# A change to a kernel

A Trainium2 kernel in raw Bass. Each change is traced through the code before it is run; then its result is given, and at the end why.

## The inputs

From the reference program:

~~~python
kernel_name = 'mk_decoder_preln_d4_seqx_r8_e74a7a'
~~~

The reference program's inputs, by name, type and shape:

~~~text
x: float32 [4, 512, 128]
ctx_1024: float32 [4, 32, 128]
mask_BxSxS2_bk0: bool [4, 512, 32]
mask_SxS2_ik1: int32 [512, 32]
L0_attn_ln1_g: float32 [128]
L0_attn_ln1_b: float32 [128]
L0_attn_wq: float32 [128, 128]
L0_attn_wk: float32 [128, 128]
L0_attn_wv: float32 [128, 128]
L0_attn_wo: float32 [128, 128]
L0_attn_ln2_g: float32 [128]
L0_attn_ln2_b: float32 [128]
L0_attn_w1: float32 [128, 512]
L0_attn_w2: float32 [512, 128]
L0_xattn_Wq: float32 [128, 128]
L0_xattn_Wkv: float32 [128, 256]
L0_xattn_Wproj: float32 [128, 128]
L0_xattn_bproj: float32 [128]
L0_ffn_gate_w: float32 [128, 8]
L0_ffn_gate_b: float32 [8]
L0_ffn_w1: float32 [8, 128, 1024]
L0_ffn_b1: float32 [8, 1024]
L0_ffn_w2: float32 [8, 512, 128]
L0_ffn_b2: float32 [8, 128]
L1_attn_rms_weight: float32 [128]
L1_attn_w_A: float32 [128, 128]
L1_attn_b_A: float32 [128]
L1_attn_w_x: float32 [128, 128]
L1_attn_w_sidegate: float32 [128, 128]
L1_attn_w_output: float32 [128, 128]
L1_attn_w_o: float32 [128, 128]
L1_xattn_Wq: float32 [128, 128]
L1_xattn_Wk: float32 [128, 128]
L1_xattn_Wv: float32 [128, 128]
L1_ffn_norm1_w: float32 [128]
L1_ffn_w1: float32 [512, 128]
L1_ffn_act_scale: float32 [1]
L1_ffn_act_bias: float32 [1]
L1_ffn_norm2_w: float32 [512]
L1_ffn_w2: float32 [128, 512]
L2_attn_qkv_w: float32 [3072, 128]
L2_attn_z_w: float32 [1024, 128]
L2_attn_b_w: float32 [8, 128]
L2_attn_a_w: float32 [8, 128]
L2_attn_conv_w: float32 [3072, 1, 4]
L2_attn_dt_bias: float32 [8]
L2_attn_A_log: float32 [8]
L2_attn_norm_w: float32 [128]
L2_attn_out_w: float32 [128, 1024]
L2_xattn_Wq: float32 [128, 128]
L2_xattn_bq: float32 [128]
L2_xattn_Wk: float32 [128, 128]
L2_xattn_bk: float32 [128]
L2_xattn_Wv: float32 [128, 128]
L2_xattn_bv: float32 [128]
L2_xattn_Wo: float32 [128, 128]
L2_xattn_bo: float32 [128]
L2_ffn_gate_w: float32 [64, 128]
L2_ffn_w_gate: float32 [64, 96, 128]
L2_ffn_w_up: float32 [64, 96, 128]
L2_ffn_w_down: float32 [64, 128, 96]
L3_attn_Wq: float32 [128, 128]
L3_attn_bq: float32 [128]
L3_attn_Wk: float32 [128, 128]
L3_attn_bk: float32 [128]
L3_attn_Wv: float32 [128, 128]
L3_attn_bv: float32 [128]
L3_attn_Wo: float32 [128, 128]
L3_attn_bo: float32 [128]
L3_attn_gamma: float32 [128]
L3_attn_beta: float32 [128]
L3_xattn_Wq: float32 [128, 128]
L3_xattn_bq: float32 [128]
L3_xattn_Wk: float32 [128, 128]
L3_xattn_bk: float32 [128]
L3_xattn_Wv: float32 [128, 128]
L3_xattn_bv: float32 [128]
L3_xattn_Wo: float32 [128, 128]
L3_xattn_bo: float32 [128]
L3_ffn_Wm: float32 [1536, 128]
L3_ffn_Wp: float32 [128, 1536]
L3_ffn_Wc1: float32 [32, 128]
L3_ffn_Wc2: float32 [1536, 32]
~~~

## The kernel

This version passes the check below. Parts that the changes do not touch are left out, as marked.

~~~python
import itertools
from contextlib import ExitStack, contextmanager
import numpy as np
import concourse.bass as bass
from concourse import mybir
ALU = mybir.AluOpType
ACT = mybir.ActivationFunctionType
AX = mybir.AxisListType
F32 = mybir.dt.float32
F32R = mybir.dt.float32r
BF16 = mybir.dt.bfloat16
I32 = mybir.dt.int32
B, S, D, M = 4, 512, 128, 32
T = B * S
P = 128
NT, TB = T // P, S // P
# ... lines 17 to 23 stand in the diff
    pass
def zero(nc):
    nc.clear_and_free_semaphores(counted)
    nc.all_engine_barrier()
    counted.clear()
@contextmanager
def stage(nc, names):
    sems = {n: nc.alloc_semaphore(f"{n}_{nc.next_id()}") for n in names.split()}
    with nc.Block() as block:
        yield block, sems
    counted.extend(sems.values())
    if len(counted) > 80:
        zero(nc)
def after(eng, sem, n):
    if n > 0:
        eng.wait_ge(sem, n)
class Chain:
    def __init__(self, eng, sem):
        self.eng, self.sem, self.n = eng, sem, 0
    def __call__(self, ins):
        self.n += 1
        ins.then_inc(self.sem, 1)
        self.eng.wait_ge(self.sem, self.n)
def sl(i, n=S):
    return slice(i * n, (i + 1) * n)
def norm(nc, k, src, dst, eps, inner=None, scaled=None, onto=None):
    with ExitStack() as mem, stage(nc, "centred squared var ln inv used ratio ln2 inv2 chain") as (block, s):
        sb = lambda n, w: mem.enter_context(nc.sbuf_tensor(f"{n}_{nc.next_id()}", [P, w], F32))
        sq, rs = sb("sq", 2 * S), sb("rs", 2 * S)
        tt = sb("tt", 2 * S) if inner else None
        xc, var = k.ps[0:4], k.ps[4:8]
        @block.tensor
        def _(pe):
            for b in range(B + 1):
                if b < B:
                    nc.tensor.matmul(xc[b][:, :], k.w["centre"], src[:, sl(b)], start=True, stop=True).then_inc(s["centred"], 1)
                if b:
                    pe.wait_ge(s["squared"], b)
                    nc.tensor.matmul(var[b - 1][:, :], k.mean, sq[:, sl((b - 1) % 2)], start=True, stop=True).then_inc(s["var"], 1)
        @block.scalar
        def _(act):
            nc.scalar.preload_act_table_set(LN_EXP)
            for b in range(B + 1):
                if b < B:
                    act.wait_ge(s["centred"], b + 1)
                    after(act, s["var"], b - 1)
                    nc.scalar.activation(sq[:, sl(b % 2)], xc[b][:, :], ACT.Square).then_inc(s["squared"], 1)
                if b:
                    c = b - 1
                    r = rs[:, sl(c % 2)]
                    act.wait_ge(s["var"], c + 1)
                    after(act, s["used"], c - 1)
                    nc.scalar.activation(r, var[c][:, :], ACT.Ln, bias=k.eps[eps]).then_inc(s["ln"], 1)
                    act.wait_ge(s["ln"], c + 1)
                    nc.scalar.activation(r, r, ACT.Exp, scale=-0.5).then_inc(s["inv"], 1)
                    if inner:
                        t = tt[:, sl(c % 2)]
                        act.wait_ge(s["ratio"], c + 1)
                        nc.scalar.activation(t, t, ACT.Ln, bias=k.eps[inner[0]]).then_inc(s["ln2"], 1)
                        act.wait_ge(s["ln2"], c + 1)
                        nc.scalar.activation(t, t, ACT.Exp, scale=-0.5).then_inc(s["inv2"], 1)
        @block.vector
        def _(dve):
            link = Chain(dve, s["chain"])
            for c in range(B):
                r, t = rs[:, sl(c % 2)], tt[:, sl(c % 2)] if inner else None
                dve.wait_ge(s["inv"], c + 1)
                if scaled:
                    link(nc.vector.scalar_tensor_tensor(out=r, in0=xc[c][:, :], scalar=scaled[0], in1=r, op0=ALU.mult, op1=ALU.mult))
                    if onto is None:
                        out = nc.vector.tensor_scalar(dst[:, sl(c)], r, scaled[1], None, ALU.add)
                    else:
                        out = nc.vector.scalar_tensor_tensor(out=onto[:, sl(c)], in0=r, scalar=scaled[1], in1=onto[:, sl(c)], op0=ALU.add, op1=ALU.add)
# ... lines 97 to 262 left out
def l0_lookup_mlp(nc, k, res, y, x):
    C = 4
    N = B * C
    names = "centred squared var ln inv h_ready added up rounded limited grid act down done chain"
    with ExitStack() as mem, stage(nc, names) as (block, s):
# ... lines 268 to 277 left out
        def _(pe):
# ... lines 279 to 295 left out
            for i in range(N + 4):
                if i < N:
# ... lines 298 to 310 left out
        def _(act):
# ... lines 312 to 331 left out
            for i in range(N + 1):
                if i < N:
# ... lines 334 to 344 left out
        def _(dve):
# ... lines 346 to 355 left out
            for i in range(N + 1):
                if i < N:
# ... lines 358 to 366 left out
                if i < N:
# ... lines 368 to 374 left out
def project(nc, k, jobs):
    with stage(nc, "product copied") as (block, s):
# ... lines 377 to 379 left out
        def _(pe):
            for i, (w, src, dst, bias, scale, c) in enumerate(steps):
# ... lines 382 to 384 left out
        def _(dve):
            for i, (w, src, dst, bias, scale, c) in enumerate(steps):
# ... lines 387 to 389 left out
def cross_attention(nc, k, x, y, q, pre, names, biased, mask=None, terms=(), spare=False):
# ... lines 391 to 393 left out
    sems = ("repeated k_ps k_added k_spread v_ps v_added v_spread consts zeroed masked centred squared var ln inv y_ready q_ps q_ready "
            "looked most turned m_ready scored exps sums values log rec normed proj done")
    with ExitStack() as mem, stage(nc, sems) as (block, s):
# ... lines 397 to 417 left out
        def _(pe):
# ... lines 419 to 436 left out
            def look(b):
# ... lines 438 to 450 left out
                for n, e in enumerate(put):
# ... lines 452 to 478 left out
            def add_up(b):
# ... lines 480 to 490 left out
                mm.then_inc(s["values"], 1)
# ... lines 492 to 518 left out
        def _(act):
# ... lines 520 to 546 left out
            for j in range(B + 1):
                if j < B:
                    act.wait_ge(s["scored"], j + 1)
                    after(act, s["values"], j - 1)
# ... lines 551 to 561 left out
        def _(dve):
# ... lines 563 to 582 left out
            def normalise(b):
                dve.wait_ge(s["rec"], b + 1)
                dve.wait_ge(s["values"], b + 1)
# ... lines 586 to 589 left out
                nc.vector.scalar_tensor_tensor(out=x[:, sl(b)], in0=out, scalar=bo, in1=x[:, sl(b)], op0=ALU.add, op1=ALU.add).then_inc(s["done"], 1)
            nc.vector.tensor_copy(crep[:, :].rearrange("p (b r m) -> p b r m", b=B, r=G),
                                  k.ctx.rearrange("p (b m) -> p b m", b=B).unsqueeze(2).broadcast_to([P, B, G, M])).then_inc(s["repeated"], 1)
            keys = seen[0][:, 0:P]
            dve.wait_ge(s["k_ps"], 1)
            if biased:
                keys = p[0][:, 0:P]
                nc.vector.tensor_scalar(keys, seen[0][:, 0:P], k.w[pre + "bk"], None, ALU.add).then_inc(s["k_added"], 1)
                dve.wait_ge(s["k_added"], 1)
            nc.vector.tensor_tensor(kbig[:, :].rearrange("p (b h m) -> p b h m", b=B, h=G),
                                    keys.rearrange("p (b m) -> p b m", b=B).unsqueeze(2).broadcast_to([P, B, G, M]), own, ALU.mult).then_inc(s["k_spread"], 1)
            for e, term in zip(put, terms):
                nc.vector.tensor_scalar(e[:, :].rearrange("p (h m) -> p h m", h=G), ident.unsqueeze(1).broadcast_to([P, G, M]),
                                        term, None, ALU.mult).then_inc(s["consts"], 1)
            if biased:
                nc.vector.tensor_scalar(qbias[:, :], k.w[pre + "bq"], scale, None, ALU.mult).then_inc(s["consts"], 1)
            else:
                nc.vector.tensor_copy(own4[:, :].rearrange("p (h d) -> p h d", h=G), ident[:, 0:G].unsqueeze(2).broadcast_to([P, G, HD])).then_inc(s["consts"], 1)
            scaled(0)
            nc.vector.tensor_scalar(minus[:, :].rearrange("p (h m) -> p h m", h=G), ident[:, 0:G].unsqueeze(2).broadcast_to([P, G, M]),
                                    -1.0, None, ALU.mult).then_inc(s["consts"], 1)
            vals = seen[1]
            dve.wait_ge(s["v_ps"], 1)
            if biased:
                vals = p[1][:, 0:S]
                nc.vector.tensor_tensor(vals.rearrange("p (b e) -> p b e", b=B), seen[1].rearrange("p (b e) -> p b e", b=B),
                                        k.w[pre + "bv"].unsqueeze(1).broadcast_to([P, B, P]), ALU.add).then_inc(s["v_added"], 1)
                dve.wait_ge(s["v_added"], 1)
            nc.vector.tensor_tensor(vbig[:, :].rearrange("p (n e) -> p n e", e=M), vals.rearrange("p (n e) -> p n e", e=M),
                                    pick.unsqueeze(1).broadcast_to([P, B * G, M]), ALU.mult).then_inc(s["v_spread"], 1)
            for i in range(1, B + 1):
                if i < B:
                    scaled(i)
                maximum(i - 1)
            for j in range(1, B + 2):
                if j >= 2:
                    finish(j - 2)
                if j <= B:
                    normalise(j - 1)
            dve.wait_ge(s["done"], B)
def load_big(nc, k, name):
    with nc.Block() as block:
        @block.sync
        def _(sp):
            sp.dma_start(k.big[:, 0:k.ap[name].shape[1]], k.ap[name]).then_inc(k.big_loaded, 16)
def layer1(nc, k, x, y, a):
    cross_attention(nc, k, x, y, a, "L0_xattn_", ("Wq", "Wk", "Wv", "Wproj"), False, mask=k.mask0, terms=(-2.0 ** 100,), spare=True)
def layer7(nc, k, x, y, a):
    cross_attention(nc, k, x, y, a, "L2_xattn_", ("Wq", "Wk", "Wv", "Wo"), True, mask=k.mask2, terms=(2.0 ** 93, -2.0 ** 93, -80.0))
def layer10(nc, k, x, y, a):
    load_big(nc, k, "big3")
    cross_attention(nc, k, x, y, a, "L3_xattn_", ("Wq", "Wk", "Wv", "Wo"), True)
def split_weights(nc, k, pool, s, wh, wl, J, pairs, loaded, slots):
    pool.wait_ge(k.big_loaded, loaded)
    for m in range(pairs * J):
        j = m % J
        src = k.big[:, 0:3 * J * P].rearrange("p (w j e) -> p w j e", w=3, j=J)[:, :, j, :]
        high, low = (t[:, (m % slots) * 3 * P:][:, 0:3 * P].rearrange("p (w e) -> p w e", w=3) for t in (wh, wl))
        after(pool, s["down"], 2 * (m - slots + 1))
        nc.gpsimd.tensor_copy(high, src).then_inc(s["w_high"], 1)
        pool.wait_ge(s["w_high"], m + 1)
        nc.gpsimd.tensor_tensor(low, src, high.bitcast(F32), ALU.subtract).then_inc(s["w_low"], 1)
def three(nc, out, w_, data, cur, start, stop):
    (dh, dl), (ph, pl) = data, w_
    nc.tensor.matmul(out, pl, dh[:, cur], start=start, stop=False)
    nc.tensor.matmul(out, ph, dl[:, cur], start=False, stop=False)
    return nc.tensor.matmul(out, ph, dh[:, cur], start=False, stop=stop)
def layer2(nc, k, x, y, a):
    G, C, SLOTS, FOUR, W_COLS = 8, 4, 4, 4, 12 * P + 8
    blocks = [[TB * b + i for b in group for i in range(TB)] for group in EXPERT_GROUPS]
    limits = [(len(bs) * 2 * P + G * (P - 1)) // P for bs in blocks]
    firsts = [sum(limits[:g]) for g in range(len(EXPERT_GROUPS) + 1)]
# ... lines 662 to 668 stand in the diff
    rows_in, rows_out = k.sorted_rows, [nc.dram_tensor(f"results_{nc.next_id()}", (n * P, D), F32).ap() for n in limits]
    with ExitStack() as mem, stage(nc, names) as (block, s):
        sb = lambda n, w_, dt=F32: mem.enter_context(nc.sbuf_tensor(f"{n}_{nc.next_id()}", [P, w_], dt))
        cg, sq, var, b2, w8t = sb("cg", G), sb("sq", 2 * S), sb("var", NT), sb("b2", P), sb("w8t", T)
        lg, d, rank, w8, mx, tot = (sb(n, c) for n, c in (("lg", NT * G), ("d", NT * G), ("rank", NT * G), ("w8", NT * G), ("mx", NT), ("tot", NT)))
        gt, eq, sel, at = sb("gt", NB * G * G), sb("eq", NB * G * G), sb("sel", 2 * NB * G), sb("at", NB * G)
        oh = [sb("oh", (len(bs) + 1) * G) for bs in blocks]
        full, need, shift, base = sb("full", G * NB), sb("need", G), sb("shift", G * G), sb("base", G)
        whole, number, passed, expert = sb("whole", NB + max(limits), I32), sb("number", NB + max(limits)), sb("passed", max(limits) * G), sb("expert", max(limits))
        where, spot, first_row, share = sb("where", 2 * NT, I32), sb("spot", 2 * NT), sb("first_row", N, I32), sb("share", 2 * NT)
        xt, out, o = sb("xt", 2 * S), sb("out", 4 * P), sb("o", 2 * S)
        tile = lambda n: k.big[:, sl(n, P)]
        ring = lambda n: k.big[:, N * P + n % SLOTS * W_COLS:][:, 0:W_COLS]
        found = lambda t, i: k.big[:, N * P + SLOTS * W_COLS + (t * 2 + i) * P:][:, 0:P]
        sg, h = (lambda n, c: a[:, n % 2 * S + c * P:][:, 0:P]), (lambda n, c: a[:, 2 * S + n % 2 * S + c * P:][:, 0:P])
        xc, small, spots = k.ps[0:B], (k.ps[4], k.ps[7]), k.ps[5:7]
        gate_bank, up_bank, down_bank = (lambda n: k.ps[2 * (n % 2)]), (lambda n: k.ps[2 * (n % 2) + 1]), (lambda n: k.ps[5 + n % 2][:, 0:P])
        by8 = lambda m: m.rearrange("p (t e) -> p t e", e=G)
        mine = lambda m, g, w_=G: m[:, blocks[g][0] * w_:(blocks[g][-1] + 1) * w_]
        @block.sync
        def _(sp):
            def fetch(n):
                g = group_of(n)
                sp.wait_ge(s["mapped"], g + 1)
                after(sp, s["down"], n - SLOTS + 1)
                row = sp.value_load(first_row[0:1, n:n + 1], min_val=0, max_val=(G - 1) * P)
                sp.dma_start(ring(n), k.ap["experts"][bass.ds(row, P), :]).then_inc(s[f"w_{n % SLOTS}"], 16)
            def bring(g):
                sp.wait_ge(s[f"scattered_{g}"], 16 * 2 * len(blocks[g]))
                for lo, hi, loaded in ((0, FOUR, "x_first"), (FOUR, limits[0], "x_in_0")) if g == 0 else ((0, limits[g], f"x_in_{g}"),):
                    dst = k.big[:, (firsts[g] + lo) * P:(firsts[g] + hi) * P].rearrange("p (n d) -> p n d", d=D)
                    sp.dma_start(dst, rows_in[g][lo * P:hi * P, :].rearrange("(n p) d -> p n d", p=P)).then_inc(s[loaded], 16)
            sp.dma_start(b2[0:G, :], k.ap["expert_bias"]).then_inc(s["bias_in"], 16)
            sp.wait_ge(k.cleared, 16 * len(EXPERT_GROUPS))
            for n in range(SLOTS - 1):
                fetch(n)
            bring(0)
            fetch(SLOTS - 1)
            for n in range(N):
                if n == 10 and len(EXPERT_GROUPS) > 1:
                    bring(1)
                if n + SLOTS < N:
                    fetch(n + SLOTS)
                g = group_of(n)
                sp.wait_ge(s["evicted"], n + 1)
                sp.dma_start(rows_out[g][sl(n - firsts[g], P), :], out[:, sl(n % 4, P)]).then_inc(s[f"stored_{n % 4}"], 16)
        @block.gpsimd
        def _(pool):
            nc.gpsimd.iota(whole[:, 0:NB], pattern=[[P, NB]], base=0, channel_multiplier=0).then_inc(s["counted"], 1)
            nc.gpsimd.iota(whole[:, NB:], pattern=[[1, max(limits)]], base=0, channel_multiplier=0).then_inc(s["counted"], 1)
            pool.wait_ge(s["counted"], 2)
            nc.gpsimd.tensor_copy(number[:, :], whole[:, :]).then_inc(s["numbered"], 1)
            for bs, m in zip(blocks, oh):
                nc.gpsimd.memset(m[:, len(bs) * G:], 0.0).then_inc(s["zeroed"], 1)
            pool.wait_ge(k.cleared, 16 * len(EXPERT_GROUPS))
            for g, bs in enumerate(blocks):
                pool.wait_ge(s["placed"], g + 1)
                for t in bs:
                    pool.wait_ge(s["normed"], t // TB + 1)
                    for i in range(2):
                        nc.gpsimd.indirect_dma_start(out=rows_in[g], out_offset=bass.IndirectOffsetOnAxis(where[:, i * NT + t:][:, 0:1], 0), in_=y[:, sl(t, P)], in_offset=None).then_inc(s[f"scattered_{g}"], 16)
            for g, bs in enumerate(blocks):
                for slot in range(4):
                    pool.wait_ge(s[f"stored_{slot}"], 16 * len(range(slot, firsts[g + 1], 4)))
                for t in bs:
                    for i in range(2):
                        nc.gpsimd.indirect_dma_start(out=found(t, i), out_offset=None, in_=rows_out[g], in_offset=bass.IndirectOffsetOnAxis(where[:, i * NT + t:][:, 0:1], 0)).then_inc(s[f"got_{t // TB}"], 16)
        @block.tensor
        def _(pe):
            def centre(b):
                for i in range(TB):
                    mm = nc.tensor.matmul(xc[b][:, sl(i, P)], x[:, sl(TB * b + i, P)], k.w["centre"], start=True, stop=True)
                mm.then_inc(s["centred"], 1)
            def score(g):
                pe.wait_ge(s["cg_ready"], 1)
                for t in blocks[g]:
                    mm = nc.tensor.matmul(small[g][:, sl(t, G)], x[:, sl(t, P)], cg[:, :], start=True, stop=True)
                mm.then_inc(s["logits"], 1)
            def place(g):
                n = len(blocks[g])
                pe.wait_ge(s["zeroed"], g + 1)
                pe.wait_ge(s["chosen"], g + 1)
                nc.tensor.matmul(spots[g][:, 0:(n + 1) * G], k.w["key_later"], oh[g][:, :], start=True, stop=False)
                for i in range(n):
                    later = oh[g][:, sl(i, G)].unsqueeze(1).broadcast_to([P, n - i, G])
                    mm = nc.tensor.matmul(by8(spots[g][:, (i + 1) * G:(n + 1) * G]), k.ones, later, start=False, stop=i == n - 1)
                mm.then_inc(s["positions"], 1)
            def turn(q):
                after(pe, s["laid"], q)
                for n in range(FOUR * q, min(FOUR * q + FOUR, N)):
                    pe.wait_ge(s["x_first" if n < FOUR else f"x_in_{group_of(n)}"], 16)
                    mm = nc.tensor.transpose(k.ps[4][:, sl(n % FOUR, P)], tile(n), k.ident)
                mm.then_inc(s["turned"], 1)
            def inner(n):
                q = n // FOUR
                pe.wait_ge(s["laid"], q + 1)
                pe.wait_ge(s[f"w_{n % SLOTS}"], 16 * (n // SLOTS + 1))
                rows = xt[:, q % 2 * S + n % FOUR * P:][:, 0:P]
                after(pe, s["silu"], C * (n - 1))
                for c in range(C):
                    mm = nc.tensor.matmul(gate_bank(n)[:, sl(c, P)], ring(n)[:, sl(c, P)], rows, start=True, stop=True)
                mm.then_inc(s["gate"], 1)
                after(pe, s["hidden"], C * (n - 1))
                for c in range(C):
                    mm = nc.tensor.matmul(up_bank(n)[:, sl(c, P)], ring(n)[:, sl(C + c, P)], rows, start=True, stop=True)
                mm.then_inc(s["up"], 1)
            def down(n):
                pe.wait_ge(s["hidden"], C * (n + 1))
                after(pe, s["evicted"], n - 1)
                for c in range(C):
                    mm = nc.tensor.matmul(down_bank(n), h(n, c), ring(n)[:, sl(2 * C + c, P)], start=c == 0, stop=c == C - 1)
                mm.then_inc(s["down"], 1)
            def flip(b):
                pe.wait_ge(s["weighed"], [b in group for group in EXPERT_GROUPS].index(True) + 1)
                after(pe, s["flat"], b)
                for i in range(TB):
                    mm = nc.tensor.transpose(k.ps[7][0:G, sl(i, P)], w8[:, sl(TB * b + i, G)], k.ident)
                mm.then_inc(s["flipped"], 1)
            def join(b):
                pe.wait_ge(s["mixed"], b + 1)
                pe.wait_ge(s["flat"], B)
                pe.wait_ge(s["bias_in"], 16)
                after(pe, s["done"], b)
                nc.tensor.matmul(k.ps[7], b2[0:G, :], w8t[0:G, sl(b)], start=True, stop=False)
                for i in range(TB):
                    mm = nc.tensor.matmul(k.ps[7][:, sl(i, P)], o[:, b % 2 * S + i * P:][:, 0:P], k.ident, start=False, stop=i == TB - 1)
                mm.then_inc(s["joined"], 1)
            nc.tensor.matmul(k.ps[7][:, 0:G], k.w["centre"], k.w["L0_ffn_gate_w"], start=True, stop=True).then_inc(s["folded"], 1)
            for g, group in enumerate(EXPERT_GROUPS):
                for b in group:
                    centre(b)
                score(g)
            for g in range(len(EXPERT_GROUPS)):
                place(g)
            pe.wait_ge(s["placed"], len(EXPERT_GROUPS))
            pe.wait_ge(s["normed"], B)
            turn(0)
            for n in range(N + 1):
                if n % FOUR == 1 and n // FOUR + 1 < turns:
                    turn(n // FOUR + 1)
                if n < N:
                    inner(n)
                if n:
                    down(n - 1)
                if n in (2, 4, 6, 8):
# ... lines 814 to 820 stand in the diff
            def square(b):
                act.wait_ge(s["centred"], b + 1)
                after(act, s["summed"], b - 1)
                nc.scalar.activation(sq[:, sl(b % 2)], xc[b], ACT.Square).then_inc(s["squared"], 1)
            def invert(g):
                r = mine(var, g, 1)
                act.wait_ge(s["summed"], EXPERT_GROUPS[g][-1] + 1)
                nc.scalar.activation(r, r, ACT.Ln, scale=1.0 / D, bias=k.eps[1e-5]).then_inc(s["rooted"], 1)
                act.wait_ge(s["rooted"], g + 1)
                nc.scalar.activation(r, r, ACT.Exp, scale=-0.5).then_inc(s["rs_ready"], 1)
            def exponents(g):
                act.wait_ge(s["shifted"], g + 1)
                nc.scalar.activation(mine(d, g, G), mine(d, g, G), ACT.Exp).then_inc(s["exps"], 1)
            def lay(q):
                act.wait_ge(s["turned"], q + 1)
                n = min(FOUR, N - FOUR * q) * P
                nc.scalar.activation(xt[:, q % 2 * S:][:, 0:n], k.ps[4][:, 0:n], ACT.Copy).then_inc(s["laid"], 1)
            def flat(b):
                act.wait_ge(s["flipped"], b + 1)
                nc.scalar.activation(w8t[0:G, sl(b)], k.ps[7][0:G, :], ACT.Copy).then_inc(s["flat"], 1)
            nc.scalar.preload_act_table_set(LN_EXP)
            act.wait_ge(s["folded"], 1)
            nc.scalar.activation(cg[:, :], k.ps[7][:, 0:G], ACT.Copy).then_inc(s["cg_ready"], 1)
            for g, group in enumerate(EXPERT_GROUPS):
                for b in group:
                    square(b)
                invert(g)
            for g in range(len(EXPERT_GROUPS)):
                exponents(g)
            lay(0)
            for n in range(N):
                if n % FOUR == 1 and n // FOUR + 1 < turns:
                    lay(n // FOUR + 1)
                if n in (3, 5, 7, 9):
                    flat((n - 3) // 2)
                act.wait_ge(s[f"w_{n % SLOTS}"], 16 * (n // SLOTS + 1))
                after(act, s["hidden"], C * (n - 1))
                act.wait_ge(s["gate"], n + 1)
                for c in range(C):
                    nc.scalar.activation(sg(n, c), gate_bank(n)[:, sl(c, P)], ACT.Silu, bias=ring(n)[:, 12 * P + C + c:][:, 0:1]).then_inc(s["silu"], 1)
        @block.vector
        def _(dve):
            link = Chain(dve, s["chain"])
            def sum_squares(b):
                dve.wait_ge(s["squared"], b + 1)
                nc.vector.tensor_reduce(var[:, sl(b, TB)], sq[:, sl(b % 2)].rearrange("p (t d) -> p t d", d=D), AX.X, ALU.add).then_inc(s["summed"], 1)
            def choose(g):
                n = len(blocks[g])
                wide = [P, n, G, G]
                logit, r = by8(mine(lg, g)), mine(var, g, 1)
                dve.wait_ge(s["logits"], g + 1)
                dve.wait_ge(s["rs_ready"], g + 1)
                link(nc.vector.tensor_tensor(logit, by8(mine(small[g], g)), r.unsqueeze(2).broadcast_to([P, n, G]), ALU.mult))
                link(nc.vector.tensor_tensor(logit, logit, k.w["L0_ffn_gate_b"].unsqueeze(1).broadcast_to([P, n, G]), ALU.add))
                this, other = logit.unsqueeze(3).broadcast_to(wide), logit.unsqueeze(2).broadcast_to(wide)
                before = k.w["before8"].rearrange("p (i j) -> p i j", j=G).unsqueeze(1).broadcast_to(wide)
                pair4 = lambda m: m[:, 0:n * G * G].rearrange("p (t i j) -> p t i j", i=G, j=G)
                nc.vector.tensor_tensor(pair4(gt), other, this, ALU.is_gt)
                link(nc.vector.tensor_tensor(pair4(eq), other, this, ALU.is_equal))
                link(nc.vector.tensor_tensor(pair4(eq), pair4(eq), before, ALU.mult))
                link(nc.vector.tensor_tensor(gt[:, 0:n * G * G], gt[:, 0:n * G * G], eq[:, 0:n * G * G], ALU.add))
                link(nc.vector.tensor_reduce(mine(rank, g), gt[:, 0:n * G * G].rearrange("p (a j) -> p a j", j=G), AX.X, ALU.add))
                nc.vector.tensor_scalar(oh[g][:, 0:n * G], mine(rank, g), 2.0, None, ALU.is_lt).then_inc(s["chosen"], 1)
            def normed(b):
                rs = var[:, sl(b, TB)].unsqueeze(2).broadcast_to([P, TB, D])
                tokens = lambda m: m.rearrange("p (t d) -> p t d", d=D)
                nc.vector.tensor_tensor(tokens(y[:, sl(b)]), tokens(xc[b]), rs, ALU.mult).then_inc(s["normed"], 1)
            def pick(dst, g, values):
                n = len(blocks[g])
                half = lambda i: sel[:, i * n * G:(i + 1) * n * G]
                for i in range(2):
                    ins = nc.vector.scalar_tensor_tensor(out=half(i), in0=mine(rank, g), scalar=float(i), in1=values, op0=ALU.is_equal, op1=ALU.mult)
# ... lines 893 to 896 left out
            def locate(g):
                n, lim = len(blocks[g]), limits[g]
                counts = spots[g][:, n * G:(n + 1) * G]
                square8 = lambda m: m[:, :].rearrange("p (i j) -> p i j", j=G)
                if g == 0:
                    dve.wait_ge(s["numbered"], 1)
                dve.wait_ge(s["positions"], g + 1)
                begun = full[:, :].rearrange("p (e n) -> p e n", e=G)
                link(nc.vector.tensor_tensor(begun, counts.unsqueeze(2).broadcast_to([P, G, NB]), number[:, 0:NB].unsqueeze(1).broadcast_to([P, G, NB]), ALU.is_gt))
                link(nc.vector.tensor_reduce(need[:, :], begun, AX.X, ALU.add))
                link(nc.vector.tensor_tensor(square8(shift), square8(k.w["before8"]), need[:, :].unsqueeze(1).broadcast_to([P, G, G]), ALU.mult))
                link(nc.vector.tensor_reduce(base[:, :], square8(shift), AX.X, ALU.add))
                tiled = base[:, :].unsqueeze(1).broadcast_to([P, n, G])
                link(nc.vector.scalar_tensor_tensor(out=by8(at[:, 0:n * G]), in0=tiled, scalar=float(P), in1=by8(spots[g][:, 0:n * G]), op0=ALU.mult, op1=ALU.add))
                link(pick(spot, g, at[:, 0:n * G]))
                lo = blocks[g][0]
                both = lambda m: m[:, :].rearrange("p (i t) -> p i t", i=2)[:, :, lo:lo + n]
                nc.vector.tensor_copy(both(where), both(spot)).then_inc(s["placed"], 1)
                starts = base[0:1, 1:G].unsqueeze(1).broadcast_to([1, lim, G - 1])
                link(nc.vector.tensor_tensor(passed[0:1, 0:lim * (G - 1)].rearrange("p (n e) -> p n e", e=G - 1), number[0:1, NB:NB + lim].unsqueeze(2).broadcast_to([1, lim, G - 1]), starts, ALU.is_ge))
                link(nc.vector.tensor_reduce(expert[0:1, 0:lim], passed[0:1, 0:lim * (G - 1)].rearrange("p (n e) -> p n e", e=G - 1), AX.X, ALU.add))
                nc.vector.tensor_scalar(first_row[0:1, firsts[g]:firsts[g] + lim], expert[0:1, 0:lim], float(P), None, ALU.mult).then_inc(s["mapped"], 1)
            def shifted(g):
                n = len(blocks[g])
                link(nc.vector.tensor_reduce(mine(mx, g, 1), by8(mine(lg, g)), AX.X, ALU.max))
                nc.vector.tensor_tensor(by8(mine(d, g)), by8(mine(lg, g)), mine(mx, g, 1).unsqueeze(2).broadcast_to([P, n, G]), ALU.subtract).then_inc(s["shifted"], 1)
            def weigh(g):
                n = len(blocks[g])
                dve.wait_ge(s["exps"], g + 1)
                link(nc.vector.scalar_tensor_tensor(out=mine(d, g), in0=mine(rank, g), scalar=2.0, in1=mine(d, g), op0=ALU.is_lt, op1=ALU.mult))
                link(nc.vector.tensor_reduce(mine(tot, g, 1), by8(mine(d, g)), AX.X, ALU.add))
                link(nc.vector.reciprocal(mine(tot, g, 1), mine(tot, g, 1)))
                nc.vector.tensor_tensor(by8(mine(w8, g)), by8(mine(d, g)), mine(tot, g, 1).unsqueeze(2).broadcast_to([P, n, G]), ALU.mult).then_inc(s["weighed"], 1)
                dve.wait_ge(s["weighed"], g + 1)
                link(pick(share, g, mine(w8, g)))
            def hidden(n):
                dve.wait_ge(s[f"w_{n % SLOTS}"], 16 * (n // SLOTS + 1))
                after(dve, s["down"], n - 1)
                dve.wait_ge(s["up"], n + 1)
                for c in range(C):
                    dve.wait_ge(s["silu"], C * n + c + 1)
                    nc.vector.scalar_tensor_tensor(out=h(n, c), in0=up_bank(n)[:, sl(c, P)], scalar=ring(n)[:, 12 * P + c:][:, 0:1], in1=sg(n, c), op0=ALU.add, op1=ALU.mult).then_inc(s["hidden"], 1)
            def evict(n):
                dve.wait_ge(s["down"], n + 1)
                after(dve, s[f"stored_{n % 4}"], 16 * (n // 4))
                nc.vector.tensor_copy(out[:, sl(n % 4, P)], down_bank(n)).then_inc(s["evicted"], 1)
            def mix(b):
                dve.wait_ge(s[f"got_{b}"], 16 * 2 * TB)
                after(dve, s["joined"], b - 1)
                for i in range(TB):
                    t = TB * b + i
                    cur = o[:, b % 2 * S + i * P:][:, 0:P]
                    link(nc.vector.tensor_scalar(cur, found(t, 0), share[:, t:t + 1], None, ALU.mult))
                    mixed = nc.vector.scalar_tensor_tensor(out=cur, in0=found(t, 1), scalar=share[:, NT + t:][:, 0:1], in1=cur, op0=ALU.mult, op1=ALU.add)
                mixed.then_inc(s["mixed"], 1)
            def add(b):
                dve.wait_ge(s["joined"], b + 1)
                nc.vector.tensor_tensor(x[:, sl(b)], x[:, sl(b)], k.ps[7], ALU.add).then_inc(s["done"], 1)
            for g, group in enumerate(EXPERT_GROUPS):
                for b in group:
                    sum_squares(b)
                choose(g)
                for b in group:
                    normed(b)
                locate(g)
            for g in range(len(EXPERT_GROUPS)):
                shifted(g)
            for g in range(len(EXPERT_GROUPS)):
                weigh(g)
            for n in range(N + 1):
                if n < N:
                    hidden(n)
                if n:
                    evict(n - 1)
                if n in MIX_AT:
# ... lines 972 to 981 stand in the diff
            "q_ps q scores shifted exps weights turned copied out done chain")
    with ExitStack() as mem, stage(nc, sems) as (block, s):
        sb = lambda n, w_, p=P: mem.enter_context(nc.sbuf_tensor(f"{n}_{nc.next_id()}", [p, w_], F32))
        sq, rs, ts, fg, sd, gt, h = ([sb(n, S) for _ in range(2)] for n in ("sq", "rs", "ts", "fg", "sd", "gt", "h"))
        kt, v, p, mx = sb("kt", B * M), sb("v", B * D, M), [sb("p", 2 * TB * M) for _ in range(2)], sb("mx", 8 * TB)
        pt = [sb("pt", S, M) for _ in range(2)]
        xc, var, gate_bank, value_bank, out_bank = k.ps[0:2], k.ps[2], k.ps[3:5], k.ps[5], k.ps[6]
        key_bank, xc_again, var_again, q_bank = k.ps[7], (*k.ps[0:2], *k.ps[3:5]), (k.ps[2], k.ps[5]), (k.ps[7], k.ps[6])
        score_bank, turn_bank, sum_bank = k.ps[0:2], (k.ps[3], k.ps[4], k.ps[2], k.ps[5]), k.ps[6:8]
        logs = lambda n: 2 * min(n, B) + max(n - B, 0)
        @block.gpsimd
        def _(pool):
            for b in range(B):
                pool.wait_ge(s["y_ready"], b + 1)
                nc.gpsimd.tensor_tensor(x[:, sl(b)], x[:, sl(b)], y[:, sl(b)], ALU.add).then_inc(s["mixed"], 1)
        @block.tensor
        def _(pe):
            def centre(n):
                after(pe, s["y_ready"], n - 1)
                nc.tensor.matmul(xc[n % 2], k.w["centre"], x[:, sl(n)], start=True, stop=True).then_inc(s["centred"], 1)
            def variance(n):
                pe.wait_ge(s["squared"], n + 1)
                after(pe, s["ln"], logs(n))
                nc.tensor.matmul(var, k.mean, sq[n % 2][:, :], start=True, stop=True).then_inc(s["var"], 1)
            def gate(b, j, name):
                g = 3 * b + j
                after(pe, s["sig"], g - 1)
                nc.tensor.matmul(gate_bank[g % 2], k.w["L1_attn_" + name], a[:, sl(b)], start=True, stop=True).then_inc(s["gates"], 1)
            def project_in(b):
                pe.wait_ge(s["a_ready"], b + 1)
                gate(b, 0, "w_output")
                after(pe, s["driven"], b)
                nc.tensor.matmul(value_bank, k.w["L1_attn_w_x"], a[:, sl(b)], start=True, stop=True).then_inc(s["value"], 1)
                gate(b, 1, "w_A")
                gate(b, 2, "w_sidegate")
            def project_out(b):
                pe.wait_ge(s["gated"], b + 1)
                if b == 0:
                    pe.wait_ge(s["vcopied"], 1)
                after(pe, s["summed"], b)
                nc.tensor.matmul(out_bank, k.w["L1_attn_w_o"], h[b % 2][:, :], start=True, stop=True).then_inc(s["proj"], 1)
            def centre_again(b):
                pe.wait_ge(s["summed"], b + 1)
                if b < 2:
                    pe.wait_ge(s["y_ready"], B - 1 + b)
                else:
                    pe.wait_ge(s["sig"], 3 * B)
                nc.tensor.matmul(xc_again[b], k.w["centre"], x[:, sl(b)], start=True, stop=True).then_inc(s["centred"], 1)
            def variance_again(b):
                pe.wait_ge(s["squared"], B + b + 1)
                pe.wait_ge(s["driven"], B)
                pe.wait_ge(s["ln"], logs(B + b - 1))
                nc.tensor.matmul(var_again[b % 2], k.mean, sq[b % 2][:, :], start=True, stop=True).then_inc(s["var"], 1)
            def queries(b):
                pe.wait_ge(s["y_ready"], B + b + 1)
                pe.wait_ge(s["summed"], B)
                pe.wait_ge(s["kcopied"], 1)
                after(pe, s["q"], b - 1)
                nc.tensor.matmul(q_bank[b % 2], k.w["L1_xattn_Wq"], y[:, sl(b)], start=True, stop=True).then_inc(s["q_ps"], 1)
            def scores(b):
                pe.wait_ge(s["q"], b + 1)
                pe.wait_ge(s["y_ready"], B + 2)
                for t in range(TB):
                    mm = nc.tensor.matmul(score_bank[b // 2][:, sl(b % 2 * TB + t, M)], a[:, sl(b * TB + t, P)], kt[:, sl(b, M)], start=True, stop=True)
                mm.then_inc(s["scores"], 1)
            def turn(b):
                pe.wait_ge(s["weights"], b // 2 + 1)
                pe.wait_ge(s["y_ready"], 2 * B)
                for t in range(TB):
                    mm = nc.tensor.transpose(turn_bank[b][0:M, sl(t, P)], p[b // 2][:, sl(b % 2 * TB + t, M)], k.ident)
                mm.then_inc(s["turned"], 1)
            def outputs(b):
                pe.wait_ge(s["copied"], b + 1)
# ... lines 1055 to 1062 left out
            mm.then_inc(s["values"], 1)
# ... lines 1064 to 1100 left out
        def _(act):
# ... lines 1102 to 1114 left out
            def sigmoids(b):
                after(act, s["gated"], b - 1)
                for j, (dst, bias) in enumerate(((sd, 0.0), (fg, k.w["L1_attn_b_A"]), (gt, 0.0))):
# ... lines 1118 to 1145 left out
            act.wait_ge(s["values"], 1)
# ... lines 1147 to 1198 left out
            def add(b):
                dve.wait_ge(s["proj"], b + 1)
                dve.wait_ge(s["mixed"], b + 1)
                nc.vector.tensor_tensor(x[:, sl(b)], x[:, sl(b)], out_bank, ALU.add).then_inc(s["summed"], 1)
# ... lines 1203 to 1244 left out
def layer5(nc, k, x, y, a):
    F, C, U, TU = 512, 4, NT // 2, 2
# ... lines 1247 to 1250 left out
    with ExitStack() as mem, stage(nc, names) as (block, s):
# ... lines 1252 to 1333 left out
        def _(act):
# ... lines 1335 to 1357 left out
            for j, w in enumerate((w1, w2)):
# ... lines 1359 to 1487 left out
def layer8(nc, k, x, y, a):
    G, F, PAIRS, R, LAG = 64, 96, B // 2, 3, 3
# ... lines 1490 to 1493 left out
    N = len(units)
    names = ("centred squared var ln inv y_ready y_high y_low w_high w_low gate up silu even odd h high low down done logits shifted exps turned stored chain rep_0 rep_1 rep_2")
    table = nc.dram_tensor(f"routing_{nc.next_id()}", (G, T), F32).ap()
    with ExitStack() as mem, stage(nc, names) as (block, s):
# ... lines 1498 to 1513 left out
        loads, last = [0] * R, []
        for q in range(N // 2):
            loads[q % R] += len(rows_of(q % J))
            last.append(16 * loads[q % R])
        @block.sync
        def _(sp):
# ... lines 1520 to 1526 left out
            for q in range(N // 2):
# ... lines 1528 to 1537 left out
        def _(pool):
# ... lines 1539 to 1549 left out
            for m in range(N // 2):
                n = 2 * m + 1
                pool.wait_ge(s["silu"], n + 1)
                pool.wait_ge(s[f"rep_{m % R}"], last[m])
                nc.gpsimd.tensor_tensor(spread_(m), spread_(m), spread(n), ALU.mult).then_inc(s["odd"], 1)
                if m + 2 < N // 2:
                    split(m + 2)
        @block.tensor
        def _(pe):
# ... lines 1559 to 1580 left out
            for n in range(N + LAG):
                if n < N:
# ... lines 1583 to 1601 left out
        def _(act):
# ... lines 1603 to 1633 left out
            for n in range(N + 1):
                if n < N:
# ... lines 1636 to 1646 left out
        def _(dve):
# ... lines 1648 to 1715 left out
            for m in range(N // 2):
                dve.wait_ge(s["silu"], 2 * m + 1)
                dve.wait_ge(s[f"rep_{m % R}"], last[m])
# ... lines 1719 to 1733 left out
            rest(N - 1)
# ... lines 1735 to 1758 left out
def delta_rule(nc, k, x, y, bufs, g, beta, nbeta, gam, ngam, rest, tot, HH):
# ... lines 1760 to 1764 left out
    two = lambda phase, *at_: [(slot, phase, n) for n, slot in enumerate(at_)]
# ... lines 1766 to 1776 left out
    with stage(nc, names) as (block, s):
# ... lines 1778 to 1908 left out
        def _(pe):
# ... lines 1910 to 1938 left out
            for m, n in early:
# ... lines 1940 to 1947 left out
                if m == 11:
                    pe.wait_ge(s["g_ready"], 1)
                    for j, w_ in enumerate((k.w["upto"], k.w["after"], k.ones)):
# ... lines 1951 to 2095 left out
        def _(act):
# ... lines 2097 to 2129 left out
            for m, n in early:
# ... lines 2131 to 2141 left out
                if m == 11:
                    act.wait_ge(s["sums"], 1)
                    for j, dst in enumerate((gam, rest, tot)):
# ... lines 2145 to 2238 left out
                    link(nc.vector.tensor_copy(after_r, k.w["after"]))
# ... lines 2240 to 2328 left out
def causal_attention(nc, k, x, y, a):
# ... lines 2330 to 2337 left out
    with ExitStack() as mem, stage(nc, names) as (block, s):
# ... lines 2339 to 2382 left out
        def _(pe):
# ... lines 2384 to 2407 left out
            def look(b, n):
# ... lines 2409 to 2417 left out
                for c, j in enumerate(js):
# ... lines 2419 to 2441 left out
            def values(u):
                b, m = divmod(u, UNITS)
                j, c = divmod(m, TB)
                w = (TB - c) * P
                pe.wait_ge(s["kept"], 2 * (u + 1))
                if m % 8 == 0:
                    after(pe, s["copied"], u // 8)
                if m == 0:
                    pe.wait_ge(s["v_spread"], b + 1)
                for g in range(GROUPS):
                    mm = nc.tensor.matmul(k.ps[6][sl(g, 32), c * P:], vj[b % 2][:, c * S + (4 * g + j) * 32:][:, 0:32], pt[u % KEEP][:, g * S:][:, 0:w],
                                          start=m % 8 == 0, stop=m % 8 == 7, tile_position=(0, 32 * g))
                mm.then_inc(s["summed"], 1)
# ... lines 2455 to 2485 left out
            for u in range(B * UNITS + LAG):
# ... lines 2487 to 2494 left out
                if 0 <= u - LAG < B * UNITS:
                    values(u - LAG)
# ... lines 2497 to 2674 left out
def layer11(nc, k, x, y, a):
    F, R, K, CAND, ROUNDS = 1536, 32, 512, 32, 6
    C, FEW = F // P, K // P
    wm, wp = k.big[:, 0:F], k.big[:, F:2 * F]
    per_step = "up act down out pooled r_ps r scores shifted exps counts reached turned count total decided".split()
    with ExitStack() as mem:
# ... lines 2681 to 2841 left out
        def map_pe(pe, s, blocks):
            N = B * blocks
# ... lines 2844 to 2849 left out
            for n in range(N):
# ... lines 2851 to 2854 left out
            down(N - 1)
# ... lines 2856 to 2980 left out
def program(nc, ap, out, cols, first, last):
    counted.clear()
    with ExitStack() as mem:
# ... lines 2984 to 2996 left out
        k.eps = {e: k.w["eps"][:, i:i + 1] for i, e in enumerate(EPSILONS)}
# ... lines 2998 to 3002 left out
        k.sorted_rows = [nc.dram_tensor(f"sorted_{n}", (SORTED * P, D), F32).ap() for n in range(len(EXPERT_GROUPS))]
# ... lines 3004 to 3030 left out
        for n in range(first, last):
# ... lines 3032 to 3114 left out
def layout(inputs):
# ... lines 3116 to 3139 left out
    pack = np.concatenate([v.astype(np.float32) for v in parts.values()], axis=1)
# ... lines 3141 to 3153 left out
~~~

## The check

Each version is built for the chip and then run in the instruction-level simulator with its race detector on. The run must end, and the outputs must be finite and agree with the reference within bounds. A version can fail by a data race, a semaphore race, a deadlock, NaN or inf, wrong values, a read of memory that it has not written, or a refusal by the build. The simulator fills memory that was never written with NaN and refuses most reads of bytes that still belong to an earlier tile. The race detector takes semaphore waits and drains, with what follows from them, as order. Queue order serves between TensorE's matmuls and transposes, except in the row-tile case below; on another engine it does not order a compute instruction's write after an earlier compute instruction's read, whatever the distance. It also counts as data races, when nothing orders them, two engines on one PSUM bank and 32-partition quadrant, reads included; two matmuls from different row tiles of one tiling mode into one bank and quadrant; and two Pool instructions in which different Q7 cores both read or both write the same 16 partitions, the cores being counted from each operand's start partition. A wait on an engine's compute instruction covers its earlier compute instructions. Most reads of SBUF or PSUM bytes last written under another tensor's name are refused, padding included.

## Change 1, to the kernel above

~~~diff
--- before.py
+++ after.py
@@ -17,7 +17,7 @@
 H, HD = 16, 8
 LN_EXP = "natural_log_exp_and_others"
 MAGIC = 12582912.0
-EXPERT_GROUPS = ((0, 1), (2, 3))
+EXPERT_GROUPS = ((0, 1, 2), (3,))
 SORTED = (max(len(g) for g in EXPERT_GROUPS) * 2 * S + 8 * (P - 1)) // P
 counted = []
 class Kit:
@@ -662,7 +662,8 @@
     N, NB = firsts[-1], max(len(bs) for bs in blocks)
     group_of = lambda n: max(g for g in range(len(EXPERT_GROUPS)) if firsts[g] <= n)
     turns = -(-N // FOUR)
-    MIX_AT = {firsts[g + 1] + 13 + 5 * i: b for g, group in enumerate(EXPERT_GROUPS[:-1]) for i, b in enumerate(group)}
+    MIX_AT = {firsts[g + 1] + 13 + 5 * i: b for g, group in enumerate(EXPERT_GROUPS[:-1]) for i, b in enumerate(group) if firsts[g + 1] + 13 + 5 * i < N - 1}
+    last = [b for b in range(B) if b not in MIX_AT.values()]
     names = ("bias_in counted numbered folded cg_ready zeroed centred squared summed rooted rs_ready logits chosen placed mapped normed exps shifted weighed "
              "positions turned laid gate up silu hidden down evicted flipped flat mixed joined done chain "
              "w_0 w_1 w_2 w_3 scattered_0 scattered_1 x_first x_in_0 x_in_1 stored_0 stored_1 stored_2 stored_3 got_0 got_1 got_2 got_3")
@@ -814,7 +815,7 @@
                     flip(n // 2 - 1)
                 if n - 1 in MIX_AT:
                     join(MIX_AT[n - 1])
-            for b in EXPERT_GROUPS[-1]:
+            for b in last:
                 join(b)
         @block.scalar
         def _(act):
@@ -972,10 +973,11 @@
                     mix(MIX_AT[n])
                 if n - 2 in MIX_AT:
                     add(MIX_AT[n - 2])
-            for b in EXPERT_GROUPS[-1]:
+            for i, b in enumerate(last):
                 mix(b)
-            for b in EXPERT_GROUPS[-1]:
-                add(b)
+                if i:
+                    add(last[i - 1])
+            add(last[-1])
             dve.wait_ge(s["done"], B)
 def layers_3_and_4(nc, k, x, y, a):
     sems = ("centred squared var ln inv y_ready a_ready mixed keys values kcopied vcopied gates value sig driven gated proj summed "
~~~

### Trace

1. The diff, hunk by hunk.
 - Hunk 1: `EXPERT_GROUPS` becomes ((0,1,2),(3,)). Through it: `SORTED`, `blocks`, `limits`, `firsts`, `NB`, `oh`, `gt`, `eq`, `sel`, `full`, `whole`, `passed`, the DRAM row tensors, and the scattered/stored counts.
 - Hunk 2: `MIX_AT` keeps only keys below N-1; the new `last` lists the batches not in it.
 - Hunk 3: the TensorE tail joins `last`; this touches `k.ps[7]` and `joined`.
 - Hunk 4: the VectorE tail alternates `mix` and `add`; this touches `o`, `x`, `mixed`, `joined`, `done`.

2. Constants. `SORTED` = (3072+1016)//128 = 31. `limits` = [31, 2040//128 = 15], `firsts` = [0,31,46], N = 46 (the old split gave 23+23 = 46), `turns` = 12, NB = 12. `MIX_AT` candidates are 44, 49, 54; only 44 < 45 survives, so `MIX_AT` = {44: 0} and `last` = [1,2,3]. The `k.big` layout depends on N, `SLOTS` and 32 found tiles, so it does not move.

3. Do the sizes hold? `gt` and `eq` go from 512 to 768 columns, and `choose(0)` writes n*64 = 768. `sel` is 192 columns, two halves of 96. `oh` is 104+40 columns, the same 144 as 72+72. `number` is 12+31 = 43 and `number[0:1, NB:NB + lim]` ends at 43. `passed` is 248 and 217 are used. `spots[0]` holds 13*8 = 104 columns, within one bank. Growth per partition is about 3 KiB, mostly `gt` and `eq`. The global SBUF total cannot be formed, because other allocations are left out.

4. Is the tile arithmetic right for 12 blocks? One expert can get at most 1536 tokens, so 12 tiles; `begun` compares with 0,128,...,1408, NB = 12 thresholds, and counts ceil(count/128). The sum of the eight ceilings is at most 31. For group 1 the extra thresholds are simply not exceeded. `rows_in[0]` has 31 tiles and `bring(0)` reads 4 and then 27. `rows_in[1]` also has 31, of which 15 are read. The clearing DMAs are left out; the printed wait on `k.cleared` is still 16*2, with two groups. The lines of `pick` after its multiply are also left out.

5. Front end: can it stall? ScalarE runs square 0, 1, 2; `square(2)` needs `summed` >= 1, and VectorE's `sum_squares(0)` gives it. `invert(0)` waits `summed` >= 3, from three sums in group 0. Then `square(3)` waits `summed` >= 2. VectorE runs `choose(0)`, three `normed`, `locate(0)`; the last waits `positions` 1 from `place(0)`, which waits `chosen` 1, already issued. TensorE has finished all `centre` and `score` calls by then, and those depend only on `cg_ready`. Nothing is circular.

6. PSUM in that phase. `normed(2)` reads bank 2, which ScalarE squares; `choose(0)` waited `rs_ready` 1, which follows `square(2)` by the `summed` >= 3 wait. `square(3)` reads bank 3 while VectorE is on banks 0-2. Score banks 4 and 7 and spot banks 5 and 6 are one per group. `score(1)` on bank 7 waits `cg_ready`, after ScalarE's read. The Trainium skill asks for guarding by bank and quadrant, and these waits do that.

7. Scatter and tile loads. `scattered_0` must reach 16*2*12 = 384, from 24 scatters; `scattered_1` 128, from 8. `turn(7)` covers tiles 28..31 and runs at n = 25; tile 31 waits `x_in_1`, loaded at SP iteration 10. SP reaches that after `evicted` 10, and the scatters of group 1 need, besides the wait on `k.cleared`, `placed` 2 and `normed` 4. `fetch(31)` at SP iteration 27 waits `mapped` 2, long met.

8. Could the gather wait on `stored_*` be met by a wrong DMA? Pool waits 8,8,8,7 stores for 31 tiles. The next store on slot 0 is n = 32, which needs `evict(32)`, which waits `stored_0` >= 128; on slot 3 n = 31 needs `stored_3` >= 112. So one store per slot is in flight and the full count means it landed. The skill's DMA page says that when two in-flight DMAs share one semaphore, a wait for the first one's count can pass before its data has landed; here each `stored_*` semaphore has only one store in flight. The final counts are 12,12,11,11 for 46 tiles, matching the issued stores.

9. `flip(0..2)` wait `weighed` 1 and `flip(3)` waits 2; `weigh(0)` fills columns for batches 0..2, so the index expression follows the grouping. `weigh(0)` runs on VectorE after `choose(1)` read bank 7 and its chain waits passed.

10. Main loop end. VectorE n = 44: `hidden(44)`, `evict(43)`, `mix(0)` waiting `got_0` 128. That gather needs stores up to tile 30 only. TensorE n = 45: `inner(45)`, `down(44)`, `join(0)` with `mixed` 1, `flat` 4 (ScalarE at n = 9). VectorE n = 45 needs `up` 46, from `inner(45)`, issued before the join. VectorE n = 46: `evict(45)` needs `down(45)`, TensorE n = 46, issued after `join(0)`, whose `mixed` was given at VectorE n = 44. Then `add(0)`, since 46-2 = 44, inside range(47). Is the key limit right? Key 44 gives add at 46 = N, the last trip, so it is.

11. Tail. TensorE: `join(1)` needs `mixed` 2, `done` 1; `join(2)` needs 3, 2; `join(3)` needs 4, 3. VectorE:
 - `mix(1)`: `joined` >= 0, no wait; writes half 1 of `o`, never used before. `mixed` 2.
 - `mix(2)`: half 0, waits `joined` >= 1, so `join(0)` has read it.
 - `add(1)`: waits `joined` 2; `join(1)` has `mixed` 2 and `done` 1. `done` 2.
 - `mix(3)`: half 1, `joined` >= 2, so `join(1)` is finished. It waits `got_3`, after all stores.
 - `add(2)`: `joined` 3 from `join(2)` with `mixed` 3, `done` 2. Then `add(3)`: `joined` 4.
 The closing wait `done` >= 4 is met by four adds.

12. Bank 7 in the tail: does `join(b)` overlap the read in `add(b-1)`? `after(pe, s["done"], b)` orders it. `mix` reads only SBUF: `found`, `share`, `o`. `found(t, i)` is written by gathers counted on `got_b`, 8 of them, 128. Inside `mix`, the linked first write orders the second instruction's read of `cur`; the unlinked last one is covered by `mixed`.

13. Numerics: routing and expert sums are per token, so regrouping only moves rows; trailing tiles get experts at most 7, inside `max_val=(G - 1) * P`. The operand shapes keep their dimension count, e.g. [P,12,8,8].

14. Weighing. The riskiest new access is `mix(3)` overwriting half 1 of `o`, closed by `after(dve, s["joined"], b - 1)`, with bank 7 closed by `after(pe, s["done"], b)`. What remains open is the unseen SBUF total and the unseen clearing DMA of the larger row tensors. No printed line leads to a failure, so the forecast is that the version should pass.

Verdict before the run: it passes the check (chance of passing: 88 in 100).

### Result

The version passed the check.

## Why change 1 passed

A near version deadlocked:

~~~text
DeadlockException: Deadlock detected!
simulate(): machine quiescent with 14 timeline(s) still parked — deadlock:
  Core 0: PE waits for DVE, DVE waits for PE.
  The program has branches, so an instruction said to be still to come may never run.
  Core 0: PE is stuck at I-3589 (EventSemaphore, just before kernel.py:792): mixed_1456 (Sem209) is 1 and must be >= 4. DVE I-4766 (TensorScalarPtr, kernel.py:950) would add 1, but comes 7 instructions after I-4755, where DVE is stuck.
  Cor
~~~

From that version to this one:

~~~diff
--- before.py
+++ after.py
@@ -663,5 +663,6 @@
     group_of = lambda n: max(g for g in range(len(EXPERT_GROUPS)) if firsts[g] <= n)
     turns = -(-N // FOUR)
-    MIX_AT = {firsts[g + 1] + 13 + 5 * i: b for g, group in enumerate(EXPERT_GROUPS[:-1]) for i, b in enumerate(group)}
+    MIX_AT = {firsts[g + 1] + 13 + 5 * i: b for g, group in enumerate(EXPERT_GROUPS[:-1]) for i, b in enumerate(group) if firsts[g + 1] + 13 + 5 * i < N - 1}
+    last = [b for b in range(B) if b not in MIX_AT.values()]
     names = ("bias_in counted numbered folded cg_ready zeroed centred squared summed rooted rs_ready logits chosen placed mapped normed exps shifted weighed "
              "positions turned laid gate up silu hidden down evicted flipped flat mixed joined done chain "
@@ -815,5 +816,5 @@
                 if n - 1 in MIX_AT:
                     join(MIX_AT[n - 1])
-            for b in EXPERT_GROUPS[-1]:
+            for b in last:
                 join(b)
         @block.scalar
@@ -973,8 +974,9 @@
                 if n - 2 in MIX_AT:
                     add(MIX_AT[n - 2])
-            for b in EXPERT_GROUPS[-1]:
+            for i, b in enumerate(last):
                 mix(b)
-            for b in EXPERT_GROUPS[-1]:
-                add(b)
+                if i:
+                    add(last[i - 1])
+            add(last[-1])
             dve.wait_ge(s["done"], B)
 def layers_3_and_4(nc, k, x, y, a):
~~~

The easiest place to break is batches 1 and 2. With `limits` 31 and 15, `firsts` is [0, 31, 46] and N is 46. The slots `firsts[g + 1] + 13 + 5 * i` are 44, 49 and 54, but VectorE's loop ends at n = 46. Only batch 0 gets a slot.

The near version kept keys 49 and 54 and ended with `EXPERT_GROUPS[-1]`, now (3,). Batches 1 and 2 were never mixed or joined. So `join(3)` asks for `mixed` 4 when only `mix(0)` has counted. The message agrees: `mixed_1456` "is 1 and must be >= 4". VectorE likely sits in `mix(3)` at `after(dve, s["joined"], b - 1)`, which wants 2 while `join(0)` gives 1; the message names only I-4755.

Here `if firsts[g + 1] + 13 + 5 * i < N - 1` drops 49 and 54, and `last = [b for b in range(B) if b not in MIX_AT.values()]` gives [1, 2, 3] to both tails. The counters then rise by one per batch in order. The rule comes from the code: the waits count batches, so each must be issued exactly once, in order, on both engines. In the starting kernel the slots were 36 and 41, both reached, and the tail covered (2, 3).

On a chip. No chip run of this version is shown, and a pass in the simulator leaves that open.

The trace in hindsight. The forecast was right. Steps 2, 10 and 11 decided it: only key 44 survives, `add(0)` falls at 46, and `mixed`, `joined` and `done` are counted through `last` = [1, 2, 3] to four. The recount agrees: limits 31 and 15, `turns` 12, 384 and 128 for the scatters, stores 8, 8, 8, 7 and then 12, 12, 11, 11. Steps 3, 4 and 14 left open the SBUF total, the clearing DMAs and the rest of `pick`, whose lines are left out; the pass settles them for this check only. The trace did not show what happens to batches 1 and 2 without the filter, which is what the near run adds.

To carry over. When a regrouping moves work slots computed from group sizes, check that each slot falls inside the loop, and that slots plus tail issue every batch once, in order, on every engine that counts batches.
